# A change to a kernel

A Trainium2 kernel in raw Bass. Each change is traced through the code before it is run; then its result is given, and at the end why.

## The inputs

From the reference program:

~~~python
kernel_name = 'mk_conv_seq_d1_conv_nhwc128_r4_9134ee'
~~~

The reference program's inputs, by name, type and shape:

~~~text
x: float32 [8, 16, 128, 32]
L0_conv_g1: float32 [32]
L0_conv_b1: float32 [32]
L0_conv_qkv_w: float32 [32, 96]
L0_conv_qkv_b: float32 [96]
L0_conv_rpb: float32 [441, 4]
L0_conv_proj_w: float32 [32, 32]
L0_conv_proj_b: float32 [32]
L0_conv_g2: float32 [32]
L0_conv_b2: float32 [32]
L0_conv_fc1_w: float32 [32, 128]
L0_conv_fc1_b: float32 [128]
L0_conv_fc2_w: float32 [128, 32]
L0_conv_fc2_b: float32 [32]
~~~

## The kernel

This version passes the check below. Parts that the changes do not touch are left out, as marked.

~~~python
from contextlib import ExitStack
import concourse.bass as bass
from concourse import mybir
B, H, W, C = 8, 16, 128, 32
HEADS, HD = 4, 8
WH, WW, SHIFT = 4, 32, 2
TOK = WH * WW
GW = W // WW
NG = H // WH
WPI = GW * NG
F = 4 * C
IMG = WPI * C
SCALE = HD ** -0.5
EPS = 1e-5
SLOT_PARTS = ((0, 0, 0, 1, 2, 1), (2, 1, 0, 0, 0, 1))
HIGH, MID, LOW = 0, 1, 2
AUX = 6
NBUF = 3
ROW = GW * 2 * NG * TOK
PAIRS = B * WPI // 2
# ... lines 21 to 27 stand in the diff
               g2=1, b2=1, fc1b=1, fc2b=1, rsel=2, vb=1, wv=128, wp=128, wpb=C, pb=C, w1=F, w2=C, id3=32)
PCOL, _at = {}, 0
for _n, _w in _WIDTHS.items():
    PCOL[_n] = (_at, _at + _w)
    _at += _w
NPCOL = _at
PSPLIT = PCOL["g2"][0]
def swin_kernel(nc, x, params, rel_i_in, rel_j_in, aux_in, scratch, out):
    fp32, bf16 = mybir.dt.float32, mybir.dt.bfloat16
    ALU, ACT, AX = mybir.AluOpType, mybir.ActivationFunctionType, mybir.AxisListType
    with ExitStack() as ctx:
# ... lines 39 to 45 left out
        par = sb("par", [128, NPCOL])
        def P(name):
            lo, hi = PCOL[name]
            return par[:, lo:hi]
        rel_i = sb("rel_i", [128, 2, 2, TOK], bf16)
        rel_j = sb("rel_j", [128, GW, 2, 2, TOK], bf16)
        ident_b = sb("ident_b", [128, 128], bf16)
        id3_b = sb("id3_b", [128, 32], bf16)
# ... lines 54 to 63 left out
        q_rows = sb("q_rows", [128, NBUF, ROW], bf16)
        k_rows = sb("k_rows", [128, NBUF, ROW], bf16)
# ... lines 66 to 72 left out
        xc = sb("xc", [128, 2, IMG])
        sq = sb("sq", [128, 2, IMG])
# ... lines 75 to 77 left out
        va = sb("va", [128, 2, 16 + WPI * HEADS * 32])
# ... lines 79 to 81 left out
        prob = sb("prob", [128, NPROB, 1024])
        oT = sb("oT", [128, 512])
        rec = sb("rec", [128, 32])
        onorm = sb("onorm", [128, 256])
        onT = sb("onT", [128, 256])
        mT2 = sb("mT2", [128, 512])
        res = sb("res", [128, 2, IMG])
        hT = [t[:, 2, :].bitcast(fp32) for t in (q_rows, k_rows)]
        def psum(name, cols):
            return ctx.enter_context(nc.psum_tensor(name, [128, cols], fp32))
# ... lines 92 to 98 stand in the diff
        d_scr = [sem("d_scr_hi"), sem("d_scr_mid"), sem("d_scr_lo")]
        d_first = two("d_first")
        d_qk = [sem(f"d_qk{i}") for i in range(NBUF)]
        d_m = two("d_m")
        d_out = two("d_out")
        zero_q, zero_k, va_ready, half_ready = sem("zero_q"), sem("zero_k"), sem("va_ready"), sem("half_ready")
        w_ready, b_ps, b_ready, pb_ps, pb_ready = (sem("w_ready"), sem("b_ps"), sem("b_ready"), sem("pb_ps"),
                                                   sem("pb_ready"))
        ident_ready, reli_ready = sem("ident_ready"), sem("reli_ready")
        relj_hi, relj_rest, relj_mid, relj_ready = sem("relj_hi"), sem("relj_rest"), sem("relj_mid"), sem("relj_ready")
        sum_done, mean_done, xc_done, sq_done = two("sum_done"), two("mean_done"), two("xc_done"), two("sq_done")
        vsum_done, var_done, rstd_done, yn_done = two("vsum_done"), two("var_done"), two("rstd_done"), two("yn_done")
        yTp_done = two("yTp_done")
        yT_done, yT2_done, xpb_done = sem("yT_done"), sem("yT2_done"), sem("xpb_done")
        qk_done, hi_done, rest_done = sem("qk_done"), sem("hi_done"), sem("rest_done")
        mid_done, lo_done, vp_done, va_done = sem("mid_done"), sem("lo_done"), sem("vp_done"), sem("va_done")
        s1_done, max_done, mT_done = sem("s1_done"), sem("max_done"), sem("mT_done")
        mhi_done, mmid_done = sem("mhi_done"), sem("mmid_done")
        s2_done, exp_done, av_done = sem("s2_done"), sem("exp_done"), sem("av_done")
        oT_done, otok_done, rec_done, on_done = sem("oT_done"), sem("otok_done"), sem("rec_done"), sem("on_done")
        onTp_done, onT_done, proj_done, x2_done = (sem("onTp_done"), sem("onT_done"), sem("proj_done"),
                                                   sem("x2_done"))
        fc1_done, gelu_done, fc2_done = sem("fc1_done"), sem("gelu_done"), sem("fc2_done")
        mT2_done, mlp_done, res_done = sem("mT2_done"), sem("mlp_done"), sem("res_done")
        block = ctx.enter_context(nc.Block())
        def after(eng, s, count):
            if count > 0:
                eng.wait_ge(s, count)
        def first_norm(n):
            return (1, 0) if n == 1 else (0, max(n - 1, 0))
        def second_norm(m):
            return 1, m + 1
        def img(b):
# ... lines 132 to 165 stand in the diff
                if n == 2:
                    for half in range(2):
                        sp.wait_ge(d_first[half], 192)
                sp.wait_ge((hi_done, mid_done, lo_done)[part], 2 * n + 2)
                sp.dma_start(scratch[n % 2, part].rearrange("a b e n -> (a b e) n"),
                             parts[:, n % 2, part, :, :].rearrange("p a n -> p (a n)")).then_inc(d_scr[part], 16)
            def gather(n, part, qk):
                sp.wait_ge(d_scr[part], 16 * (n + 1))
                if n >= NBUF:
                    sp.wait_ge(s2_done, PPI * (n - NBUF + 1))
                else:
                    sp.wait_ge((zero_q, zero_k)[qk], n + 1)
                for s in range(6):
                    if SLOT_PARTS[qk][s] == part:
# ... lines 180 to 194 stand in the diff
                sp.dma_start(dst, aux_in[0, 0:1, :].to_broadcast([4, ROW // 2])).then_inc(d_qk[n % NBUF], 16)
            def send_max(k):
                b, wx = k // GW, k % GW
                for at, t, done in ((AUX, m_hi, mhi_done), (AUX + 32, m_mid, mmid_done)):
                    sp.wait_ge(done, k + 1)
                    sp.dma_start(q_rows[at:128:64, b % NBUF, wx * 1024:(wx + 1) * 1024],
                                 t[:, k % 2, :]).then_inc(d_m[k % 2], 16)
            scatter(0, HIGH)
            scatter(0, MID)
# ... lines 204 to 211 stand in the diff
                n = b + 2
# ... lines 213 to 239 stand in the diff
            for i in range(2):
                sp.wait_ge(d_out[i], 16 * (B // 2))
        @block.gpsimd
# ... lines 243 to 248 stand in the diff
                pool.wait_ge(mean_done[i], seq + 1)
                after(pool, yn_done[i], seq)
                pool.tensor_tensor(per_window(xc[:, i, :]), per_window(img(n)),
                                   mean[:, i, :].unsqueeze(2).to_broadcast([128, WPI, C]),
                                   ALU.subtract).then_inc(xc_done[i], 1)
            def power(t):
                i, seq = t
                pool.wait_ge(var_done[i], seq + 1)
                after(pool, yn_done[i], seq)
                pool.tensor_tensor(rstd[:, i, :], var[:, i, :], neghalf[:], ALU.pow).then_inc(rstd_done[i], 1)
            def scale(t):
                i, seq = t
# ... lines 261 to 271 left out
            def add_proj_bias(b):
                pool.wait_ge(pb_ready, 1)
                pool.wait_ge(xc_done[first_norm(b)[0]], first_norm(b)[1] + 1)
                pool.tensor_tensor(per_window(img(b)), per_window(img(b)),
                                   pb[:].unsqueeze(1).to_broadcast([128, WPI, C]), ALU.add).then_inc(xpb_done, 1)
            power(first_norm(0))
            power(first_norm(1))
            for n in range(2):
                for hh in range(2):
                    low_part(n, hh)
            pool.memset(q_rows[:, 1, :].bitcast(fp32), 0.0).then_inc(zero_q, 1)
            center(first_norm(2), 2)
# ... lines 284 to 314 stand in the diff
                dve.tensor_reduce(ssum[:, i, :], per_window(img(n)), AX.X, ALU.add).then_inc(sum_done[i], 1)
                dve.wait_ge(sum_done[i], seq + 1)
                dve.tensor_scalar(mean[:, i, :], ssum[:, i, :], 1.0 / C, None, ALU.mult).then_inc(mean_done[i], 1)
            def variances(t):
                i, seq = t
                dve.wait_ge(sq_done[i], seq + 1)
                after(dve, rstd_done[i], seq)
                dve.tensor_reduce(vsum[:, i, :], per_window(sq[:, i, :]), AX.X, ALU.add).then_inc(vsum_done[i], 1)
                dve.wait_ge(vsum_done[i], seq + 1)
                dve.tensor_scalar(var[:, i, :], vsum[:, i, :], 1.0 / C, EPS, ALU.mult, ALU.add).then_inc(var_done[i], 1)
# ... lines 325 to 330 stand in the diff
            def scale(t):
                i, seq = t
                dve.wait_ge(rstd_done[i], seq + 1)
                dve.tensor_tensor(per_window(yn[:, i, :]), per_window(xc[:, i, :]),
                                  rstd[:, i, :].unsqueeze(2).to_broadcast([128, WPI, C]),
                                  ALU.mult).then_inc(yn_done[i], 1)
            def remainder(n, hh, src):
                after(dve, lo_done, 2 * (n - 1) + hh + 1)
                dve.wait_ge(hi_done, 2 * n + hh + 1)
                dve.scalar_tensor_tensor(rest[:, hh, :], src, qk_bias[:, hh:hh + 1], parts[:, n % 2, HIGH, hh, :],
                                         ALU.add, ALU.subtract).then_inc(rest_done, 1)
# ... lines 342 to 349 left out
            def middle_max(k):
                dve.wait_ge(mhi_done, k + 1)
                after(dve, d_m[k % 2], 32 * (k // 2))
                dve.tensor_tensor(m_mid[:, k % 2, :], Q1[0:16, 0:TOK], m_hi[:, k % 2, :],
                                  ALU.subtract).then_inc(mmid_done, 1)
# ... lines 355 to 362 left out
            def add_attention(q):
                dve.wait_ge(proj_done, q + 1)
                dve.wait_ge(xpb_done, q // 2 + 1)
                xs = img(q // 2).rearrange("p (g t c) -> p t g c", g=NG, t=GW)[:, 2 * (q % 2):2 * (q % 2) + 2]
                dve.tensor_tensor(xs, xs, pch[:, 0:256].rearrange("p (t g c) -> p t g c", t=2, g=NG),
                                  ALU.add).then_inc(x2_done, 1)
            def mlp_out(m):
                dve.wait_ge(fc2_done, m + 1)
                after(dve, mlp_done, m)
                dve.tensor_scalar(mT2[:], pav[:], P("fc2b"), None, ALU.add).then_inc(mT2_done, 1)
# ... lines 373 to 379 stand in the diff
            dve.wait_ge(d_par[0], 16)
            dve.tensor_tensor(wqk_c[:].rearrange("p (a n) -> p a n", a=2), P("wqk").rearrange("p (a n) -> p a n", a=2),
                              P("colscale").unsqueeze(1).to_broadcast([128, 2, 128]), ALU.mult).then_inc(w_ready, 1)
            dve.wait_ge(w_ready, 1)
            dve.tensor_scalar(wqk[:], wqk_c[:], P("g1"), None, ALU.mult).then_inc(w_ready, 1)
            variances(first_norm(0))
# ... lines 386 to 404 stand in the diff
            for hh in range(2):
# ... lines 406 to 460 stand in the diff
                i, seq = t
                act.wait_ge(xc_done[i], seq + 1)
                after(act, vsum_done[i], seq)
                act.activation(sq[:, i, :], xc[:, i, :], ACT.Square).then_inc(sq_done[i], 1)
            def copy_yT(n, src):
                i, seq = first_norm(n)
                act.wait_ge(yTp_done[i], seq + 1)
                after(act, vp_done, n - 1)
                act.activation(yT[:, n % 2, :], src, ACT.Copy).then_inc(yT_done, 1)
            def copy_yT2(m, src):
                i, seq = second_norm(m)
                act.wait_ge(yTp_done[i], seq + 1)
                act.activation(yT2[:, m, :], src, ACT.Copy).then_inc(yT2_done, 1)
            def high_part(n, hh, src):
                act.wait_ge(qk_done, 2 * n + hh + 1)
                after(act, d_scr[HIGH], 16 * (n - 1))
                act.activation(parts[:, n % 2, HIGH, hh, :], src, ACT.Identity,
                               bias=qk_bias[:, hh:hh + 1]).then_inc(hi_done, 1)
            def middle_part(n, hh):
                act.wait_ge(rest_done, 2 * n + hh + 1)
                after(act, d_scr[MID], 16 * (n - 1))
                act.activation(parts[:, n % 2, MID, hh, :], rest[:, hh, :], ACT.Copy).then_inc(mid_done, 1)
            def values(n):
                act.wait_ge(vp_done, n + 1)
                after(act, av_done, PPI * (n - 1))
                act.activation(va[:, n % 2, 16:].rearrange("p (n c) -> p n c", c=32)[:, :, 0:HD],
                               Q0.rearrange("p (n c) -> p n c", c=HD), ACT.Copy).then_inc(va_done, 1)
            def high_max(k):
                act.wait_ge(mT_done, k + 1)
                after(act, d_m[k % 2], 32 * (k // 2))
                act.activation(m_hi[:, k % 2, :], Q1[0:16, 0:TOK], ACT.Copy).then_inc(mhi_done, 1)
            def exponential(j):
                act.wait_ge(s2_done, j + 1)
                after(act, av_done, j - NPROB + 1)
                act.activation(prob[:, j % NPROB, :], ps2[:], ACT.Exp).then_inc(exp_done, 1)
            def gelu(m, half):
                act.wait_ge(fc1_done, 2 * m + half + 1)
# ... lines 498 to 572 stand in the diff
                i, seq = first_norm(n)
                pe.wait_ge(yn_done[i], seq + 1)
                for g in range(NG):
                    mm = pe.transpose(dst[:, 128 * g:128 * (g + 1)], yn[:, i, 128 * g:128 * (g + 1)], P("ident"))
                mm.then_inc(yTp_done[i], 1)
            def transpose_second(m, dst):
                i, seq = second_norm(m)
                pe.wait_ge(yn_done[i], seq + 1)
                for g in range(NG):
                    mm = pe.transpose(dst[:, 128 * g:128 * (g + 1)], yn[:, i, 128 * g:128 * (g + 1)], P("ident"))
                mm.then_inc(yTp_done[i], 1)
# ... lines 584 to 648 left out
            def weighted_values(j):
# ... lines 650 to 657 left out
                for wi in range(2):
                    g, wx = 2 * (j % 2) + wi, j % PPI // 2
                    for h in range(HEADS):
                        at = 16 * (1 - wi) + ((g * GW + wx) * HEADS + h) * 32
                        src = (h % 2) * 512 + (h // 2) * 256 + wi * 128
                        mm = pe.matmul(pav[32 * h:32 * (h + 1), 128 * (j % 4):128 * (j % 4 + 1)],
                                       va[:, b % 2, at:at + 32], prob[:, j % NPROB, src:src + 128],
                                       start=wi == 0, stop=wi == 1)
                mm.then_inc(av_done, 1)
# ... lines 667 to 681 stand in the diff
                                   stop=True)
                    if wx % 2 == 1:
                        mm.then_inc(fc1_done, 1)
            def fc2(m):
# ... lines 686 to 693 stand in the diff
                    mm = pe.matmul(pav[32 * wx:32 * (wx + 1), :], P("w2"), hT[m % 2][:, 512 * wx:512 * (wx + 1)],
                                   start=True, stop=True)
# ... lines 696 to 708 stand in the diff
                mm = pe.matmul(ps1[:, hh:hh + 1], wqk_c[:, 128 * hh:128 * (hh + 1)], P("b1"), start=True, stop=True)
            mm.then_inc(b_ps, 1)
            transpose_first(0, Q0)
            pe.wait_ge(w_ready, 2)
            project_qk(0, 0, pch[:])
            project_qk(0, 1, pav[:])
# ... lines 715 to 718 left out
            pe.matmul(ps1[:, 256:257], P("w1")[0:32, :], P("b2")[0:32, :], start=True, stop=True).then_inc(b_ps, 1)
            project_qk(1, 0, ps2[:, 0:512])
            project_qk(1, 1, ps2[:, 512:1024])
            project_v(0)
            pe.wait_ge(b_ready, 2)
            pe.matmul(ps1[:, 512:512 + C], v_bias[:], P("wpb"), start=True, stop=True).then_inc(pb_ps, 1)
            pe.wait_ge(reli_ready, 1)
# ... lines 726 to 803 stand in the diff
    x = x.reshape(B, NG, WH, GW, WW, C).transpose(2, 4, 0, 1, 3, 5)
    return np.ascontiguousarray(x.reshape(TOK, B * IMG))
def _from_tokens(y):
    import numpy as np
    y = y.reshape(WH, WW, B, NG, GW, C).transpose(2, 3, 0, 4, 1, 5).reshape(B, H, W, C)
    return np.ascontiguousarray(np.roll(y, (SHIFT, SHIFT), axis=(1, 2)))
def _pack(p):
# ... lines 811 to 815 left out
    def part(name):
# ... lines 817 to 821 left out
    scale = np.repeat([SCALE, 1.0], 64).astype(np.float32)
# ... lines 823 to 829 left out
    put("id3", np.tile(np.eye(32, dtype=np.float32), (4, 1)))
    rows = np.arange(128)
    put("rsel", np.stack([-(rows >= 32).astype(np.float32), -(rows >= 64).astype(np.float32)], 1))
    wqk, wv, wp, qkb = part("wqk"), part("wv"), part("wp"), part("qkb")
    part("wpb")[0:C] = p["proj_w"]
    for hh in range(2):
        heads = [2 * hh + e for e in range(2)]
        for qk in range(2):
# ... lines 838 to 875 left out
    both = np.stack([q, k]).reshape(2, 16, ROW)
# ... lines 877 to 884 left out
    rel_i, rel_j = _rel(p["rpb"])
# ... lines 886 to 888 left out
    scratch = nc.dram_tensor("slots", (2, 3, 2, GW, 16, 1024), mybir.dt.bfloat16, kind="Internal").ap()
# ... lines 890 to 893 left out
~~~

## The check

Each version is built for the chip and then run in the instruction-level simulator with its race detector on. The run must end, and the outputs must be finite and agree with the reference within bounds. A version can fail by a data race, a semaphore race, a deadlock, NaN or inf, wrong values, a read of memory that it has not written, or a refusal by the build. The simulator fills memory that was never written with NaN and refuses most reads of bytes that still belong to an earlier tile. The race detector takes semaphore waits and drains, with what follows from them, as order. Queue order serves between TensorE's matmuls and transposes, except in the row-tile case below; on another engine it does not order a compute instruction's write after an earlier compute instruction's read, whatever the distance. It also counts as data races, when nothing orders them, two engines on one PSUM bank and 32-partition quadrant, reads included; two matmuls from different row tiles of one tiling mode into one bank and quadrant; and two Pool instructions in which different Q7 cores both read or both write the same 16 partitions, the cores being counted from each operand's start partition. A wait on an engine's compute instruction covers its earlier compute instructions. Most reads of SBUF or PSUM bytes last written under another tensor's name are refused, padding included.

## Change 1, to the kernel above

~~~diff
--- before.py
+++ after.py
@@ -21,7 +21,7 @@
 PPI = WPI // 2
 GROUPS = PAIRS // 2
 OCTETS = PAIRS // 4
-LEAD = 5
+LEAD = 4
 AV_LAG = 2
 NPROB = 4
 _WIDTHS = dict(g1=1, b1=1, qkb=2, qks=1, colscale=128, wqk=256, ident=128,
@@ -92,7 +92,7 @@
         ps1, ps2, pq = psum("ps1", 1024), psum("ps2", 1024), psum("pq", 1024)
         pav, pch = psum("pav", 512), psum("pch", 512)
         Q0, Q1 = pq[:, 0:512], pq[:, 512:1024]
-        FC1 = (ps1, ps2, pq)
+        FC1 = (ps1, pq, ps2)
         d_x = [sem(f"d_x{b}") for b in range(B)]
         d_par, d_reli, d_relj = two("d_par"), sem("d_reli"), sem("d_relj")
         d_aux = [sem(f"d_aux{i}") for i in range(NBUF)]
@@ -132,34 +132,38 @@
             return X[:, b * IMG:(b + 1) * IMG]
         def per_window(t):
             return t.rearrange("p (n c) -> p n c", c=C)
+        def gather_first(eng, part, qk, half):
+            eng.wait_ge(d_scr[part], 16)
+            eng.wait_ge((zero_q, zero_k)[qk], 1)
+            for s in range(6):
+                if SLOT_PARTS[qk][s] == part:
+                    dst = (q_rows, k_rows)[qk][s:128:8, 0, :].rearrange("p (a n) -> p a n", a=GW)
+                    src = scratch[0, part, qk].rearrange("a e n -> e a n")
+                    eng.dma_start(dst[:, 2 * half:2 * half + 2], src[:, 2 * half:2 * half + 2]) \
+                        .then_inc(d_first[half], 16)
         def window_rows(P_, hh, wi):
             at = ((P_ % PPI // 2 * 2 + hh) * NG + 2 * (P_ % 2) + wi) * TOK
             return slice(at, at + TOK)
         def gathered(n):
             return 16 * (13 * (n // NBUF) + (12 if n % NBUF else 0))
-        def out_bank(m):
-            return pav if m <= 2 else pch
-        FIRST, LAST = -LEAD, PAIRS + 16
-        FC1_STEP = [PAIRS + m for m in range(B - 1)] + [PAIRS + 11]
-        FC2_STEP = [PAIRS + 2 + m for m in range(B - 1)] + [PAIRS + 12]
-        TOUT_STEP = [PAIRS + 3 + m for m in range(B - 1)] + [PAIRS + 13]
+        FIRST = -LEAD
         @block.sync
         def _(sp):
             sp.dma_start(img(0), x[:, 0:IMG]).then_inc(d_x[0], 16)
-            sp.dma_start(par[:, 0:PSPLIT], params[:, 0:PSPLIT]).then_inc(d_par[0], 16)
             sp.dma_start(img(1), x[:, IMG:2 * IMG]).then_inc(d_x[1], 16)
+            sp.dma_start(prob[:, 0, 0:512], rel_i_in).then_inc(d_reli, 16)
             sp.dma_start(par[:, PSPLIT:], params[:, PSPLIT:]).then_inc(d_par[1], 16)
-            sp.dma_start(prob[:, 0, 0:512], rel_i_in).then_inc(d_reli, 16)
             def aux_rows(i):
                 sp.wait_ge(zero_q, i + 1)
                 sp.dma_start(q_rows[AUX:128:8, i, :].bitcast(fp32), aux_in[0]).then_inc(d_aux[i], 16)
                 sp.wait_ge(zero_k, i + 1)
                 sp.dma_start(k_rows[AUX:128:8, i, :].bitcast(fp32), aux_in[1]).then_inc(d_aux[i], 16)
-            aux_rows(0)
             for part in range(3):
                 sp.dma_start(prob[32 * part:32 * (part + 1), 2:4, :].rearrange("p a n -> p (a n)"),
                              rel_j_in).then_inc(d_relj, 16)
+            aux_rows(0)
             sp.dma_start(img(2), x[:, 2 * IMG:3 * IMG]).then_inc(d_x[2], 16)
+            sp.dma_start(img(3), x[:, 3 * IMG:4 * IMG]).then_inc(d_x[3], 16)
             def scatter(n, part):
                 if n > 2:
                     sp.wait_ge(d_qk[(n - 2) % NBUF], gathered(n - 2))
@@ -180,15 +184,6 @@
                         dst = (q_rows, k_rows)[qk][s:128:8, n % NBUF, :].rearrange("p (a n) -> p a n", a=GW)
                         src = scratch[n % 2, part, qk].rearrange("a e n -> e a n")
                         sp.dma_start(dst, src).then_inc(d_qk[n % NBUF], 16)
-            def gather_first(part, qk, half):
-                sp.wait_ge(d_scr[part], 16)
-                sp.wait_ge((zero_q, zero_k)[qk], 1)
-                for s in range(6):
-                    if SLOT_PARTS[qk][s] == part:
-                        dst = (q_rows, k_rows)[qk][s:128:8, 0, :].rearrange("p (a n) -> p a n", a=GW)
-                        src = scratch[0, part, qk].rearrange("a e n -> e a n")
-                        sp.dma_start(dst[:, 2 * half:2 * half + 2], src[:, 2 * half:2 * half + 2]) \
-                            .then_inc(d_first[half], 16)
             def clear_max(n):
                 sp.wait_ge(s2_done, PPI * (n - NBUF + 1))
                 dst = q_rows[AUX:128:32, n % NBUF, :].bitcast(fp32)
@@ -204,8 +199,7 @@
             scatter(0, LOW)
             for half in range(2):
                 for part in range(3):
-                    for qk in range(2):
-                        gather_first(part, qk, half)
+                    gather_first(sp, part, 0, half)
             aux_rows(1)
             for p in range(FIRST, PAIRS):
                 b, s = p // PPI, p % PPI
@@ -213,27 +207,26 @@
                 if p % 2 == 0 and 0 <= (p + 2) // 2 < GROUPS:
                     send_max((p + 2) // 2)
                 if s == 0 and 1 <= b + 1 < B:
-                    gather(b + 1, MID, 0)
-                    gather(b + 1, MID, 1)
-                if s == 1:
-                    if 1 <= b + 1 < B:
-                        gather(b + 1, LOW, 0)
-                        gather(b + 1, LOW, 1)
-                    if 3 <= b + 3 < B:
-                        sp.dma_start(img(b + 3), x[:, (b + 3) * IMG:(b + 4) * IMG]).then_inc(d_x[b + 3], 16)
-                if s == 2 and b == 0:
+                    gather(b + 1, LOW, 0)
+                    gather(b + 1, LOW, 1)
+                if s == 1 and b == 0:
                     aux_rows(2)
+                if s == 1 and b + 4 < B:
+                    sp.dma_start(img(b + 4), x[:, (b + 4) * IMG:(b + 5) * IMG]).then_inc(d_x[b + 4], 16)
                 if n < B:
+                    if s == 3 and n >= NBUF:
+                        clear_max(n)
                     if s == 4:
                         scatter(n, HIGH)
-                    if s == 5 and n >= NBUF:
-                        clear_max(n)
-                    if s == 6:
+                    if s == 5:
                         scatter(n, MID)
                         gather(n, HIGH, 0)
-                    if s == 7:
+                    if s == 6:
                         scatter(n, LOW)
                         gather(n, HIGH, 1)
+                    if s == 7:
+                        gather(n, MID, 0)
+                        gather(n, MID, 1)
             for m in range(B):
                 sp.wait_ge(res_done, m + 1)
                 sp.dma_start(out[:, m * IMG:(m + 1) * IMG], res[:, m % 2, :]).then_inc(d_out[m % 2], 16)
@@ -243,6 +236,10 @@
         def _(pool):
             pool.memset(q_rows[:, 0, :].bitcast(fp32), 0.0).then_inc(zero_q, 1)
             pool.memset(neghalf[:], -0.5).then_inc(half_ready, 1)
+            pool.memset(va[:], 0.0).then_inc(va_ready, 1)
+            pool.wait_ge(va_ready, 1)
+            pool.memset(va[:, :, 16:].rearrange("p a (n c) -> p a n c", c=32)[:, :, :, HD:HD + 1],
+                        1.0).then_inc(va_ready, 1)
             pool.wait_ge(half_ready, 1)
             def center(t, n):
                 i, seq = t
@@ -284,31 +281,36 @@
             power(first_norm(2))
             scale(first_norm(2))
             pool.memset(q_rows[:, 2, :].bitcast(fp32), 0.0).then_inc(zero_q, 1)
-            for p in range(0, PAIRS + 12):
+            for p in range(0, PAIRS + 1):
                 b, s = p // PPI, p % PPI
                 n = b + 2
                 if s == 0 and 0 <= b - 2 < B:
-                    power(second_norm(b - 2))
-                if s == 1 and 0 <= b - 2 < B:
                     scale(second_norm(b - 2))
+                if s == 2 and b < B:
+                    add_proj_bias(b)
                 if s == 2 and b + 3 < B:
                     center(first_norm(b + 3), b + 3)
-                if s == 2 and b < B:
-                    add_proj_bias(b)
-                if s == 3 and n < B:
+                if s == 2 and n < B:
                     low_part(n, 0)
                 if s == 4 and b + 3 < B:
                     power(first_norm(b + 3))
                 if s == 5 and n < B:
                     low_part(n, 1)
+                if s == 5 and 0 <= b - 1 < B:
+                    center(second_norm(b - 1), b - 1)
                 if s == 6 and b + 3 < B:
                     scale(first_norm(b + 3))
-                if s == 6 and 0 <= b - 1 < B:
-                    center(second_norm(b - 1), b - 1)
+                if s == 7 and 0 <= b - 1 < B:
+                    power(second_norm(b - 1))
+            i, seq = second_norm(B - 1)
+            pool.wait_ge(xc_done[i], seq + 1)
+            pool.wait_ge(vsum_done[i], seq)
+            pool.tensor_tensor(sq[:, i, :], xc[:, i, :], xc[:, i, :], ALU.mult).then_inc(sq_done[i], 1)
+            power(second_norm(B - 1))
+            scale(second_norm(B - 1))
         @block.vector
         def _(dve):
             dve.memset(k_rows[:, 0, :].bitcast(fp32), 0.0).then_inc(zero_k, 1)
-            dve.memset(va[:], 0.0).then_inc(va_ready, 1)
             def means(t, n):
                 i, seq = t
                 after(dve, xc_done[i], seq)
@@ -325,6 +327,7 @@
             def center(t, n):
                 i, seq = t
                 dve.wait_ge(mean_done[i], seq + 1)
+                after(dve, yn_done[i], seq)
                 dve.tensor_tensor(per_window(xc[:, i, :]), per_window(img(n)),
                                   mean[:, i, :].unsqueeze(2).to_broadcast([128, WPI, C]),
                                   ALU.subtract).then_inc(xc_done[i], 1)
@@ -373,7 +376,7 @@
             def add_residual(m):
                 dve.wait_ge(mlp_done, m + 1)
                 after(dve, d_out[m % 2], 16 * (m // 2))
-                dve.tensor_tensor(res[:, m % 2, :], out_bank(m)[:], img(m), ALU.add).then_inc(res_done, 1)
+                dve.tensor_tensor(res[:, m % 2, :], pch[:], img(m), ALU.add).then_inc(res_done, 1)
             dve.wait_ge(d_x[0], 16)
             means(first_norm(0), 0)
             center(first_norm(0), 0)
@@ -386,19 +389,20 @@
             dve.wait_ge(d_x[1], 16)
             means(first_norm(1), 1)
             center(first_norm(1), 1)
-            scale(first_norm(0))
-            variances(first_norm(1))
             dve.wait_ge(b_ps, 1)
             dve.scalar_tensor_tensor(qk_bias[:], P("qkb"), P("qks"), ps1[:, 0:2], ALU.mult,
                                      ALU.add).then_inc(b_ready, 1)
             dve.wait_ge(b_ready, 1)
+            scale(first_norm(0))
+            variances(first_norm(1))
             dve.wait_ge(d_par[1], 16)
             dve.tensor_copy(b1wide[:], P("b1").to_broadcast([128, 128])).then_inc(w_ready, 1)
             dve.tensor_scalar(wv[:], P("wv"), P("g1"), None, ALU.mult).then_inc(w_ready, 1)
             remainder(0, 0, pch[:])
+            remainder(0, 1, pav[:])
             scale(first_norm(1))
-            remainder(0, 1, pav[:])
             dve.tensor_scalar(w1[:], P("w1"), P("g2"), None, ALU.mult).then_inc(w_ready, 1)
+            dve.memset(k_rows[:, 1, :].bitcast(fp32), 0.0).then_inc(zero_k, 1)
             dve.wait_ge(b_ps, 2)
             dve.tensor_scalar(v_bias[:], ps1[:, 128:256], P("vb"), None, ALU.add).then_inc(b_ready, 1)
             dve.tensor_tensor(f_bias[:], ps1[:, 256:257], P("fc1b"), ALU.add).then_inc(b_ready, 1)
@@ -406,55 +410,74 @@
                 remainder(1, hh, ps2[:, 512 * hh:512 * (hh + 1)])
             dve.wait_ge(pb_ps, 1)
             dve.tensor_tensor(pb[:], ps1[:, 512:512 + C], P("pb"), ALU.add).then_inc(pb_ready, 1)
-            dve.wait_ge(va_ready, 1)
-            dve.memset(va[:, :, 16:].rearrange("p a (n c) -> p a n c", c=32)[:, :, :, HD:HD + 1],
-                       1.0).then_inc(va_ready, 1)
-            dve.memset(k_rows[:, 1, :].bitcast(fp32), 0.0).then_inc(zero_k, 1)
+            def relj_remainder(a):
+                dve.wait_ge(relj_hi, a + 1)
+                dve.scalar_tensor_tensor(relj32[:, 1024 * a:1024 * (a + 1)], relj_b[:, 1024 * a:1024 * (a + 1)],
+                                         P("rsel")[0:96, 0:1], relj32[:, 1024 * a:1024 * (a + 1)], ALU.mult,
+                                         ALU.add).then_inc(relj_rest, 1)
+            def relj_low(a):
+                dve.wait_ge(relj_mid, a + 1)
+                dve.scalar_tensor_tensor(relj_b[:, 1024 * a:1024 * (a + 1)], relj_b[:, 1024 * a:1024 * (a + 1)],
+                                         P("rsel")[0:96, 1:2], relj32[:, 1024 * a:1024 * (a + 1)], ALU.mult,
+                                         ALU.add).then_inc(relj_ready, 1)
+            relj32 = prob[0:96, 2:4, :].rearrange("p a n -> p (a n)")
+            relj_b = rel_j[0:96].rearrange("p c e h n -> p (c e h n)")
+            relj_remainder(0)
+            relj_remainder(1)
+            relj_low(0)
+            relj_low(1)
             dve.wait_ge(d_x[2], 16)
             means(first_norm(2), 2)
-            relj32 = prob[0:96, 2:4, :].rearrange("p a n -> p (a n)")
-            relj_b = rel_j[0:96].rearrange("p c e h n -> p (c e h n)")
-            def relj_remainder():
-                dve.wait_ge(relj_hi, 1)
-                dve.scalar_tensor_tensor(relj32, relj_b, P("rsel")[0:96, 0:1], relj32, ALU.mult,
-                                         ALU.add).then_inc(relj_rest, 1)
-            def relj_low():
-                dve.wait_ge(relj_mid, 1)
-                dve.scalar_tensor_tensor(relj_b, relj_b, P("rsel")[0:96, 1:2], relj32, ALU.mult,
-                                         ALU.add).then_inc(relj_ready, 1)
-            relj_remainder()
             variances(first_norm(2))
-            relj_low()
-            for p in range(FIRST, LAST):
+            def copy_oT(q):
+                dve.wait_ge(av_done, 4 * q + 4)
+                dve.wait_ge(otok_done, q)
+                dve.tensor_copy(oT[:], pav[:]).then_inc(oT_done, 1)
+            def copy_onT(q):
+                dve.wait_ge(onTp_done, q + 1)
+                dve.wait_ge(proj_done, q)
+                dve.tensor_copy(onT[:], pch[:, 0:256]).then_inc(onT_done, 1)
+            for p in range(FIRST, PAIRS):
                 b, s = p // PPI, p % PPI
                 n = b + 2
-                if p % 2 == 0 and 0 <= (p + 2) // 2 < GROUPS:
-                    middle_max((p + 2) // 2)
-                if (p - 9) % 4 == 0 and 0 <= (p - 9) // 4 < OCTETS:
-                    add_attention((p - 9) // 4)
-                if s == 0 and 0 <= b - 2 < B:
-                    variances(second_norm(b - 2))
+                if p % 4 == 0 and 0 <= (p - 8) // 4 < OCTETS:
+                    add_attention((p - 8) // 4)
                 if s == 1 and 3 <= b + 3 < B:
                     dve.wait_ge(d_x[b + 3], 16)
                     means(first_norm(b + 3), b + 3)
+                if p % 4 == 2 and 0 <= (p - 6) // 4 < OCTETS:
+                    normalize((p - 6) // 4)
                 if p >= 0 and n < B and s in (2, 4):
                     remainder(n, s // 2 - 1, Q0)
-                if (p - 7) % 4 == 0 and 0 <= (p - 7) // 4 < OCTETS:
-                    normalize((p - 7) // 4)
-                if s == 4 and 3 <= b + 3 < B:
-                    variances(first_norm(b + 3))
-                if s == 5 and 0 <= b - 1 < B:
+                if s == 4 and 0 <= b - 1 < B:
                     dve.wait_ge(x2_done, 2 * b)
                     means(second_norm(b - 1), b - 1)
-                for m in range(B):
-                    if p == FC2_STEP[m]:
-                        mlp_out(m)
-                    if p == TOUT_STEP[m]:
-                        add_residual(m)
+                if s == 5 and 3 <= b + 3 < B:
+                    variances(first_norm(b + 3))
+                if s == 7 and 0 <= b - 1 < B:
+                    variances(second_norm(b - 1))
+                if p % 2 == 0 and 0 <= (p + 2) // 2 < GROUPS:
+                    middle_max((p + 2) // 2)
                 if 0 <= p + LEAD < PAIRS:
                     row_max(p + LEAD)
-                if p == 2:
+                if p == 1:
                     dve.memset(k_rows[:, 2, :].bitcast(fp32), 0.0).then_inc(zero_k, 1)
+            add_attention(OCTETS - 2)
+            copy_oT(OCTETS - 1)
+            normalize(OCTETS - 1)
+            copy_onT(OCTETS - 1)
+            mlp_out(0)
+            add_attention(OCTETS - 1)
+            dve.wait_ge(x2_done, OCTETS)
+            means(second_norm(B - 1), B - 1)
+            center(second_norm(B - 1), B - 1)
+            add_residual(0)
+            mlp_out(1)
+            variances(second_norm(B - 1))
+            add_residual(1)
+            for m in range(2, B):
+                mlp_out(m)
+                add_residual(m)
         @block.scalar
         def _(act):
             def square(t):
@@ -498,75 +521,83 @@
                 after(act, fc2_done, m - 1)
                 act.activation(hT[m % 2][:, 1024 * half:1024 * (half + 1)], FC1[(2 * m + half) % 3][:], ACT.Gelu,
                                bias=f_bias[:]).then_inc(gelu_done, 1)
+            act.dma_start(par[:, 0:PSPLIT], params[:, 0:PSPLIT]).then_inc(d_par[0], 16)
+            relj32 = prob[0:96, 2:4, :].rearrange("p a n -> p (a n)")
+            relj_b = rel_j[0:96].rearrange("p c e h n -> p (c e h n)")
+            square(first_norm(0))
             act.wait_ge(d_par[0], 16)
             act.activation(ident_b[:], P("ident"), ACT.Copy).then_inc(ident_ready, 1)
-            square(first_norm(0))
             square(first_norm(1))
+            act.wait_ge(d_reli, 16)
+            act.activation(rel_i[:].rearrange("p e h n -> p (e h n)"), prob[:, 0, 0:512],
+                           ACT.Copy).then_inc(reli_ready, 1)
+            act.wait_ge(d_par[1], 16)
+            act.activation(id3_b[:], P("id3"), ACT.Copy).then_inc(ident_ready, 1)
             copy_yT(0, Q0)
             act.wait_ge(b_ready, 1)
             high_part(0, 0, pch[:])
             high_part(0, 1, pav[:])
-            act.wait_ge(d_par[1], 16)
-            act.activation(id3_b[:], P("id3"), ACT.Copy).then_inc(ident_ready, 1)
             middle_part(0, 0)
+            middle_part(0, 1)
             copy_yT(1, Q1)
-            middle_part(0, 1)
+            for part in range(3):
+                gather_first(act, part, 1, 0)
             for hh in range(2):
                 high_part(1, hh, ps2[:, 512 * hh:512 * (hh + 1)])
-            act.wait_ge(d_reli, 16)
-            act.activation(rel_i[:].rearrange("p e h n -> p (e h n)"), prob[:, 0, 0:512],
-                           ACT.Copy).then_inc(reli_ready, 1)
+            act.wait_ge(d_relj, 48)
+            for a in range(2):
+                act.activation(relj_b[:, 1024 * a:1024 * (a + 1)], relj32[:, 1024 * a:1024 * (a + 1)],
+                               ACT.Copy).then_inc(relj_hi, 1)
+            for part in range(3):
+                gather_first(act, part, 1, 1)
+            for hh in range(2):
+                middle_part(1, hh)
+            for a in range(2):
+                act.wait_ge(relj_rest, a + 1)
+                act.activation(relj_b[:, 1024 * a:1024 * (a + 1)], relj32[:, 1024 * a:1024 * (a + 1)],
+                               ACT.Copy).then_inc(relj_mid, 1)
             act.wait_ge(va_ready, 2)
             values(0)
-            for hh in range(2):
-                middle_part(1, hh)
-            relj32 = prob[0:96, 2:4, :].rearrange("p a n -> p (a n)")
-            relj_b = rel_j[0:96].rearrange("p c e h n -> p (c e h n)")
-            act.wait_ge(d_relj, 48)
-            act.activation(relj_b, relj32, ACT.Copy).then_inc(relj_hi, 1)
             square(first_norm(2))
-            act.wait_ge(relj_rest, 1)
-            act.activation(relj_b, relj32, ACT.Copy).then_inc(relj_mid, 1)
-            for p in range(FIRST, LAST):
+            for p in range(FIRST, PAIRS):
                 b, s = p // PPI, p % PPI
                 n = b + 2
-                if p % 2 == 0 and 0 <= (p + 2) // 2 < GROUPS:
-                    high_max((p + 2) // 2)
-                if (p - 8) % 4 == 0 and 0 <= (p - 8) // 4 < OCTETS:
-                    q = (p - 8) // 4
+                if p >= 0 and n < B:
+                    if s == 0:
+                        copy_yT(n, Q0)
+                    if s in (1, 3):
+                        high_part(n, s // 2, Q0)
+                    if s in (2, 4):
+                        middle_part(n, s // 2 - 1)
+                if p % 4 == 3 and 0 <= (p - 7) // 4 < OCTETS:
+                    q = (p - 7) // 4
                     act.wait_ge(onTp_done, q + 1)
                     after(act, proj_done, q)
                     act.activation(onT[:], pch[:, 0:256], ACT.Copy).then_inc(onT_done, 1)
-                if (p - 6) % 4 == 0 and 0 <= (p - 6) // 4 < OCTETS:
-                    q = (p - 6) // 4
+                if s == 5 and 1 <= b + 1 < B:
+                    values(b + 1)
+                if s == 7 and 0 <= b - 2 < B - 3:
+                    copy_yT2(b - 2, Q0)
+                if p == PAIRS - 5:
+                    copy_yT2(B - 3, Q0)
+                if p % 4 == 1 and 0 <= (p - 5) // 4 < OCTETS:
+                    q = (p - 5) // 4
                     act.wait_ge(av_done, 4 * q + 4)
                     after(act, otok_done, q)
                     act.activation(oT[:], pav[:], ACT.Copy).then_inc(oT_done, 1)
-                if p >= 0 and n < B:
-                    if s == 0:
-                        copy_yT(n, Q0)
-                    if s in (2, 4):
-                        high_part(n, s // 2 - 1, Q0)
-                    if s in (3, 5):
-                        middle_part(n, s // 2 - 1)
-                if s == 6 and 1 <= b + 1 < B:
-                    values(b + 1)
-                if s == 7 and 0 <= b - 2 <= B - 3:
-                    copy_yT2(b - 2, Q0)
-                if p == PAIRS + 2:
-                    copy_yT2(B - 2, pch[:])
-                if p == PAIRS + 11:
-                    copy_yT2(B - 1, pch[:])
+                if p % 2 == 0 and 0 <= (p + 2) // 2 < GROUPS:
+                    high_max((p + 2) // 2)
                 if 0 <= p < PAIRS:
                     exponential(p)
                 if s == 3 and 3 <= b + 3 < B:
                     square(first_norm(b + 3))
-                if s == 7 and 0 <= b - 1 < B:
+                if s == 6 and 0 <= b - 1 < B:
                     square(second_norm(b - 1))
-                for m in range(B):
-                    if p == FC1_STEP[m]:
-                        gelu(m, 0)
-                        gelu(m, 1)
+            for m in range(B):
+                if m >= B - 2:
+                    copy_yT2(m, pch[:])
+                gelu(m, 0)
+                gelu(m, 1)
         @block.tensor
         def _(pe):
             def transpose_first(n, dst):
@@ -667,15 +698,13 @@
             def fc1(m):
                 pe.wait_ge(yT2_done, m + 1)
                 if m == 0:
-                    pe.wait_ge(b_ready, 3)
                     pe.wait_ge(max_done, PAIRS)
+                    pe.wait_ge(mmid_done, GROUPS)
+                    pe.wait_ge(yT2_done, B - 2)
+                else:
+                    pe.wait_ge(gelu_done, 2 * m - 1)
+                if m == 1:
                     pe.wait_ge(exp_done, PAIRS)
-                else:
-                    pe.wait_ge(gelu_done, max(2 * m - 1, 0))
-                    if m == 1:
-                        pe.wait_ge(va_done, B)
-                        pe.wait_ge(yT2_done, B - 2)
-                        pe.wait_ge(mmid_done, GROUPS)
                 for wx in range(GW):
                     bank = FC1[(2 * m + wx // 2) % 3][:, 512 * (wx % 2):512 * (wx % 2 + 1)]
                     mm = pe.matmul(bank, w1[32 * wx:32 * (wx + 1), :], yT2[32 * wx:32 * (wx + 1), m, :], start=True,
@@ -686,8 +715,6 @@
                 pe.wait_ge(gelu_done, 2 * m + 2)
                 if m == 0:
                     pe.wait_ge(oT_done, OCTETS)
-                elif m <= 3:
-                    pe.wait_ge(res_done, m)
                 else:
                     pe.wait_ge(mT2_done, m)
                 for wx in range(GW):
@@ -696,13 +723,13 @@
                 mm.then_inc(fc2_done, 1)
             def transpose_out(m):
                 pe.wait_ge(mT2_done, m + 1)
-                if m == 3:
+                if m == 0:
                     pe.wait_ge(x2_done, OCTETS)
                 after(pe, res_done, m)
-                if m == B - 1:
-                    pe.wait_ge(yT2_done, B)
+                if m >= B - 4:
+                    pe.wait_ge(yT2_done, B - 1 if m == B - 4 else B)
                 for g in range(NG):
-                    mm = pe.transpose(out_bank(m)[:, 128 * g:128 * (g + 1)], mT2[:, 128 * g:128 * (g + 1)], P("ident"))
+                    mm = pe.transpose(pch[:, 128 * g:128 * (g + 1)], mT2[:, 128 * g:128 * (g + 1)], P("ident"))
                 mm.then_inc(mlp_done, 1)
             pe.wait_ge(w_ready, 1)
             for hh in range(2):
@@ -726,78 +753,100 @@
             pe.wait_ge(ident_ready, 1)
             pe.wait_ge(b_ready, 3)
             pe.wait_ge(pb_ready, 1)
-            for p in range(FIRST, LAST):
+            def tokens_first(q):
+                pe.wait_ge(oT_done, q + 1)
+                after(pe, x2_done, q)
+                for u in range(4):
+                    mm = pe.transpose(pch[:, 128 * u:128 * (u + 1)], oT[:, 128 * u:128 * (u + 1)], P("ident"))
+                mm.then_inc(otok_done, 1)
+            def channels_first(q):
+                pe.wait_ge(on_done, q + 1)
+                for t in range(2):
+                    mm = pe.transpose(pch[:, 128 * t:128 * (t + 1)], onorm[:, 128 * t:128 * (t + 1)], P("ident"))
+                mm.then_inc(onTp_done, 1)
+            def project_out(q):
+                pe.wait_ge(onT_done, q + 1)
+                for t in range(2):
+                    mm = pe.matmul(pch[:, 128 * t:128 * (t + 1)], onT[:, 128 * t:128 * (t + 1)], P("wp"),
+                                   start=True, stop=True)
+                mm.then_inc(proj_done, 1)
+            for p in range(FIRST, PAIRS):
                 b, s = p // PPI, p % PPI
                 n = b + 2
-                if p % 2 == 0 and 0 <= (p + 2) // 2 < GROUPS:
-                    transpose_max((p + 2) // 2)
-                if (p - 8) % 4 == 0 and 0 <= (p - 8) // 4 < OCTETS:
-                    q = (p - 8) // 4
-                    pe.wait_ge(on_done, q + 1)
-                    for t in range(2):
-                        mm = pe.transpose(pch[:, 128 * t:128 * (t + 1)], onorm[:, 128 * t:128 * (t + 1)], P("ident"))
-                    mm.then_inc(onTp_done, 1)
-                if (p - 9) % 4 == 0 and 0 <= (p - 9) // 4 < OCTETS:
-                    q = (p - 9) // 4
-                    pe.wait_ge(onT_done, q + 1)
-                    for t in range(2):
-                        mm = pe.matmul(pch[:, 128 * t:128 * (t + 1)], onT[:, 128 * t:128 * (t + 1)], P("wp"),
-                                       start=True, stop=True)
-                    mm.then_inc(proj_done, 1)
-                if (p - 7) % 4 == 0 and 0 <= (p - 7) // 4 < OCTETS:
-                    q = (p - 7) // 4
-                    pe.wait_ge(oT_done, q + 1)
-                    after(pe, x2_done, q)
-                    if q == OCTETS - 1:
-                        pe.wait_ge(yT2_done, B - 1)
-                    for u in range(4):
-                        mm = pe.transpose(pch[:, 128 * u:128 * (u + 1)], oT[:, 128 * u:128 * (u + 1)], P("ident"))
-                    mm.then_inc(otok_done, 1)
+                if p % 4 == 3 and 0 <= (p - 7) // 4 < OCTETS:
+                    channels_first((p - 7) // 4)
+                if p % 4 == 0 and 0 <= (p - 8) // 4 < OCTETS:
+                    project_out((p - 8) // 4)
                 if p >= 0 and n < B:
                     if s == 0:
                         pe.wait_ge(va_done, n - 1)
                         after(pe, yT2_done, n - 4)
                         transpose_first(n, Q0)
-                    if s == 2:
+                    if s == 1:
                         project_qk(n, 0, Q0)
-                    if s == 4:
+                    if s == 3:
                         pe.wait_ge(rest_done, 2 * n + 1)
                         project_qk(n, 1, Q0)
-                if s == 6 and 1 <= b + 1 < B:
+                if p % 4 == 2 and 0 <= (p - 6) // 4 < OCTETS:
+                    tokens_first((p - 6) // 4)
+                if s == 5 and 1 <= b + 1 < B:
                     if n < B:
                         pe.wait_ge(rest_done, 2 * n + 2)
                     else:
-                        after(pe, yT2_done, b - 2)
+                        pe.wait_ge(yT2_done, b - 2)
                     project_v(b + 1)
-                if s == 7 and 0 <= b - 2 <= B - 3:
+                if s == 7 and 0 <= b - 2 < B - 3:
                     pe.wait_ge(va_done, min(b + 2, B))
-                    after(pe, yT2_done, b - 2)
                     transpose_second(b - 2, Q0)
-                if p == PAIRS + 2:
-                    pe.wait_ge(x2_done, OCTETS - 1)
-                    transpose_second(B - 2, pch)
-                if p == PAIRS + 11:
-                    pe.wait_ge(res_done, B - 1)
-                    transpose_second(B - 1, pch)
-                for m in range(B):
-                    if p == TOUT_STEP[m]:
-                        transpose_out(m)
+                if p == PAIRS - 5:
+                    pe.wait_ge(yT2_done, B - 3)
+                    transpose_second(B - 3, Q0)
                 if 0 <= p - AV_LAG < PAIRS:
                     weighted_values(p - AV_LAG)
                 if 0 <= p < PAIRS:
                     bias_s2(p)
+                if p % 2 == 0 and 0 <= (p + 2) // 2 < GROUPS:
+                    transpose_max((p + 2) // 2)
                 if 0 <= p + LEAD < PAIRS:
                     bias_s1(p + LEAD)
-                for m in range(B):
-                    if p == FC2_STEP[m]:
-                        fc2(m)
                 if 0 <= p < PAIRS:
                     scores_s2(p)
                 if 0 <= p + LEAD < PAIRS:
                     scores_s1(p + LEAD)
-                for m in range(B):
-                    if p == FC1_STEP[m]:
-                        fc1(m)
+            fc1(0)
+            project_out(OCTETS - 2)
+            weighted_values(PAIRS - 2)
+            weighted_values(PAIRS - 1)
+            fc1(1)
+            tokens_first(OCTETS - 1)
+            fc2(0)
+            channels_first(OCTETS - 1)
+            project_out(OCTETS - 1)
+            fc1(2)
+            transpose_out(0)
+            fc2(1)
+            fc1(3)
+            transpose_out(1)
+            fc2(2)
+            fc1(4)
+            transpose_out(2)
+            pe.wait_ge(res_done, 3)
+            transpose_second(B - 2, pch)
+            fc2(3)
+            fc1(5)
+            transpose_out(3)
+            fc2(4)
+            fc1(6)
+            transpose_out(4)
+            pe.wait_ge(res_done, 5)
+            transpose_second(B - 1, pch)
+            fc2(5)
+            fc1(7)
+            transpose_out(5)
+            fc2(6)
+            transpose_out(6)
+            fc2(7)
+            transpose_out(7)
 def _to_tokens(x):
     import numpy as np
     x = np.roll(x, (-SHIFT, -SHIFT), axis=(1, 2))
~~~

### Trace

1. Diff in order.
   - Constants: LEAD 5 to 4, and FC1 becomes (ps1, pq, ps2).
   - Helpers: `gather_first` takes an engine. `out_bank` and the step tables go.
   - SP: loads are reordered, with img(3) up front. SP gathers only the q part of image 0. Scatter, gather and `clear_max` steps move.
   - Pool: va memsets move here, low/center/power steps shift, and a tail squares image 7 into sq.
   - DVE: prelude reordered, relj split in halves, loop steps moved, and a tail (`copy_oT`, `copy_onT`, mlp and residual) added. `add_residual` reads pch only.
   - ACT: par load, k gathers, relj halves, and a tail of gelu plus `copy_yT2(m, pch)` for m = 6, 7.
   - PE: waits of `fc1`, `fc2` and `transpose_out` change, and the tail is written out by hand.

2. Does splitting `gather_first` over two engines break d_first or d_scr? Per half there are 6 q and 6 k slots, so 12 × 16 = 192, which `sp.wait_ge(d_first[half], 192)` expects. ACT waits d_scr[part] ≥ 16. `scatter(1, part)` is issued only after SP's own wait for that 16, so the wait always refers to scatter 0. Closed.

3. Does the prelude deadlock? ACT stops at `gather_first(act, LOW, 1, 0)` for d_scr[LOW], which needs lo_done 2. Pool's low parts of image 0 need mid_done 2, and ACT issued both middle parts before. DVE needs hi_done 3, which ACT gives after that gather, and PE's project_qk(1) needs yT_done 2, also issued before it. `aux_rows(2)` at p=1 needs zero_k 3, issued by DVE at its p=1 after row_max(5). That needs nothing SP sends later than p=0. Closed.

4. Do the relj halves expose the second half? relj_ready now counts 2, and the lines that wait on it are left out; the old total was 1. Columns 1024 and up are indices 2 and 3 of rel_j's GW dim, first used by pair 0, in `bias_s2(0)`. `relj_low(1)` precedes row_max(0) on DVE, and PE reaches `bias_s2(0)` in step 0, after a transpose of pair maxima 0 and 1 at p=-2. That chain covers `relj_low(1)`. The copies themselves are ordered by relj_hi a+1, relj_rest a+1 and relj_mid a+1.

5. Does LEAD = 4 starve `transpose_max`? At p=-2, k=0 needs row_max(0) and row_max(1), given at p=-4 and p=-3. At p=20, k=11 needs pairs 22 and 23, done at steps 18 and 19. At p=60, k=31 needs pairs 62 and 63, done at 58 and 59. Enough.

6. SP counts: n=3 has `clear_max` at p=11, HIGH gathers at 13 and 14, MID at 15, LOW at 16. That is 13 × 16 = 208 = gathered(3). Image 3's first s1 is at p=20. `scatter(3)` waits d_qk[1] ≥ 192, complete from gathers issued by p=0.

7. Q0 is shared. At s=0 PE waits va_done n-1. Project_qk(n,1) at s=3 waits rest_done 2n+1, and project_v at s=5 waits rest_done 2n+2. For b=6 it waits yT2_done 4, given by p=47. Transpose_second(5) at p=59 waits yT2_done 5, reached at p=55. These hold.

8. FC1 rotation: fc1(0) writes ps1 and pq. Max_done 64, mmid_done 32 and yT2_done 6 cover their readers. fc1(1) writes ps2 and ps1, with exp_done 64 and gelu_done 1. fc1(5) takes indices 10 and 11, that is pq and ps2, previously read by gelus 7 and 8, and it waits gelu_done 9. Right.

9. Normalisation of image 7: Pool squares after xc_done[1] ≥ 9 and vsum_done[1] ≥ 8. DVE then waits sq_done[1] ≥ 9, and DVE's center waits yn_done[1] ≥ 8, so mixed increments stay ordered. `copy_oT(15)` waits av_done 64 and otok_done 15. fc2(0) waits oT_done 16 before writing pav. This part stands.

10. pch in the tail. PE issues `transpose_out(2)`, `pe.wait_ge(res_done, 3)`, `transpose_second(B - 2, pch)`, `fc2(3)`, `fc1(5)`, `transpose_out(3)`. Who reads pch after transpose_second(6)? ACT does, through `copy_yT2(m, pch)` with m=6. Is that read finished before transpose_out(3) writes the same bank? The waits of `transpose_out(3)` are mT2_done ≥ 4 and res_done ≥ 3. The guard `if m >= B - 4` starts at m=4, so m=3 has no yT2 wait.

11. Could fc2(3) or fc1(5) imply the copy? fc2(3) waits gelu_done 8 and mT2_done 3. fc1(5) waits yT2_done 6, already reached in the loop, and gelu_done 9. The seventh yT2 increment is not required by either. Through DVE: mT2_done 4 comes from mlp_out(3), which waits fc2_done 4 and mlp_done 3. Neither involves copy_yT2(6).

12. ACT's own order makes it worse. In `for m in range(B)` copy_yT2(6) stands after gelu(5, 0) and gelu(5, 1), which wait fc1_done 11 and 12, given by fc1(5). PE goes straight from fc1(5) to transpose_out(3), while ACT still has two 1024-column gelus before the copy. PE overwrites pch[:, 0:512] before or during the read, and nothing orders the pair. The PSUM page of the Trainium skill says a TensorE write and a ScalarE read of one bank and quadrant must be kept apart by a semaphore, and that the chip does not arbitrate.

13. The rest: second(7) is followed by transpose_out(5), guarded by yT2_done 8. ACT can reach copy 7 after gelu(6), fed by fc1(6) before it. transpose_out(4) waits yT2_done 7, one transpose too late for the step 10 case. No cyclic wait appears in the tail: fc1(6) waits yT2_done 7, and copy 6 itself waits only yTp_done, long given, and stands behind gelu(5), whose fc1_done 12 and fc2_done 4 come from fc1(5) and fc2(3), both before fc1(6).

14. The steps traced show no deadlock. The one fault is the unordered pch pair: ACT's read in copy_yT2(6) against PE's write in transpose_out(3). It exists on every schedule and would also put wrong activations into image 6, but the race detector should report it before any comparison of values. The forecast is a data race.

Verdict before the run: it fails with a data race (chance of passing: 4 in 100).

### Result

The version failed with a data race.

~~~text
PsumBankConflict: PSUM bank conflict (core 0): Activation READ(pch) and the earlier PE WRITE(pch) both use PSUM bank 7, partitions 0-31, and nothing orders them: the earlier instruction is PE instruction #2889 and engine Activation is only synchronized with PE instructions through #2885.
Prior Instruction I-5413 :  PE Matmult out=[dt.float32@pch_set+384:[[512, 128], [1, 128]]] in=[dt.float32@par_set+389:[[1036, 128], [1, 128]], dt.float32@mT2_set+384:[[512, 128], [1, 128]]] start_tensor_calc=True stop_tensor_calc=True is_transpose=True tile_size=(128, 128) tile_position=(0, 0)  update:S[mlp_done]++1
Current Instruction I-2020 : ACT Activation wait:S[yTp_done1]>=8 out=[dt.float32@yT2_set+3072:[[4096, 128], [1, 512]]] in=[dt.float32@pch_set:[[512, 128], [1, 512]], 0, 1, 0] func=ActivationFunctionType.Copy  update:S[yT2_done]++1
~~~

## Trying a fix

Steps 10 to 12 found this. PE #2889 is the fourth transpose of `transpose_out(3)` (`mT2_set+384`); I-2020, waiting for `yTp_done1` at 8, is `copy_yT2(6, pch)`. #2885 closes `fc1(5)`. Step 13 clears the 8 wait; only m=3 needs adding, at 7.

~~~diff
--- before.py
+++ after.py
@@ -727,6 +727,6 @@
                     pe.wait_ge(x2_done, OCTETS)
                 after(pe, res_done, m)
-                if m >= B - 4:
-                    pe.wait_ge(yT2_done, B - 1 if m == B - 4 else B)
+                if m >= B - 5:
+                    pe.wait_ge(yT2_done, B - 1 if m <= B - 4 else B)
                 for g in range(NG):
                     mm = pe.transpose(pch[:, 128 * g:128 * (g + 1)], mT2[:, 128 * g:128 * (g + 1)], P("ident"))
~~~

With `yT2_done` at 7, `transpose_out(3)` starts only after copy 6 has read pch. The risk is a cycle: that copy follows gelu(5), which needs `fc1_done` 12 and `fc2_done` 4, both given by PE before the wait. m=4 must stay at 7, since `transpose_second(7)` comes after it. m=5 onward keeps 8. A fault in the tail or in left-out lines, hidden by the first, remains possible. Chance of passing: 88 in 100.

The patched version passed the check.

The check passed, so the added order closes no cycle; the patched version was not run on a chip. The patch cures the fault and gives up overlap of `transpose_out(3)` with gelu(5). Moving `copy_yT2(6, pch)` ahead of gelu(5) on ACT would keep that overlap, with the wait still needed (not run). "m=4 must stay at 7" is too strong: 8 would deadlock, but `fc1(6)` already waits for 7.

## Why change 1 failed

The deciding rule is in the message and in the Trainium skill's PSUM page: two engines on one bank and quadrant need a semaphore between them. The kernel before the change had `pe.wait_ge(yT2_done, B - 1)` at `q == OCTETS - 1`, before the next pch write. A run on a chip could go wrong too, with a collision error or with image 6 taking overwritten activations (not run).

The trace in hindsight. The forecast was right. Steps 10 to 12 decided it, and they hold. Steps 3 and 4 rested partly on left-out lines: step 3 on the waits of `low_part` and `project_qk`, step 4 on the waits on relj_ready and the body of `transpose_max`. The patched version keeps the relj split, the LEAD of 4 and the gather order, and so settles those doubts for the check only.

To carry over. Where two writes share a PSUM bank and quadrant, in a loop or in a written-out tail, list each access by another engine between them and find the wait, direct or through other waits, that puts the second write after it. Check the boundary index of any guard such as `m >= B - 4` against the actual issue order.
